# A change to a kernel

A Trainium2 kernel in raw Bass. Each change is traced through the code before it is run; then its result is given, and at the end why.

## The kernel

This version passes the check below. Parts that the changes do not touch are left out, as marked.

~~~python
import concourse.bass as bass
from concourse import mybir
from contextlib import ExitStack
def build(nc, x, pairs, edges, tails, mats_dram, rows_dram, bias_rows, cols, w_edge, out, N, E, F, FE):
    mats = list(mats_dram)
    fp32, bf16, fp16, i32 = mybir.dt.float32, mybir.dt.bfloat16, mybir.dt.float16, mybir.dt.int32
    ALU, ACT, AX = mybir.AluOpType, mybir.ActivationFunctionType, mybir.AxisListType
    P, U = 128, 8
    GE = P * U
    NG = -(-E // GE)
    NG += -NG % 4
    NT = NG * U
    FT, RT = E // P, E % P
    NPAD_E = NG * GE - E
    NB = -(-N // P)
    CB = 7
    assert NB % CB == 0 and F % 32 == 0 and F < P and RT
    NCH = NB // CB
    CW = CB * P
    NP = NB * P
    AW = NP + P
    MAXK = -(-N // P) + 1
# ... lines 23 to 28 stand in the diff
    KW = NB * WN
    EV = -(-VW // 4)
    assert N == NV * NVT * WN and NVT <= P and BW <= P and 2 * KW <= 512 and VW % 4 == 1 and E > P
# ... lines 32 to 38 left out
    with ctx:
        def sb(name, shape, dt=fp32):
            return ctx.enter_context(nc.sbuf_tensor(name, shape, dt))
        def pb(name, shape, dt=fp32):
            return ctx.enter_context(nc.psum_tensor(name, shape, dt))
# ... lines 44 to 50 stand in the diff
        ea6_dram = nc.dram_tensor("ea6_dram", (P, NG * 2 * KE), bf16, kind="Internal").ap()
        blocks_dram = nc.dram_tensor("blocks_dram", (NBLK, P, NB * P), bf16, kind="Internal").ap()
        parts_dram = nc.dram_tensor("parts_dram", (NP, 3 * F), bf16, kind="Internal").ap()
        idx_all = sb("idx_all", [P, NG, U], i32)
        dstrel = sb("dstrel", [P, NG, U])
        X = sb("X", [P, NB, F])
        TAB = sb("TAB", [P, NB, F])
# ... lines 58 to 69 left out
        ident = sb("ident", [P, P])
        identb = sb("identb", [P, P], bf16)
        iota0 = sb("iota0", [P, P])
        iotak = sb("iotak", [P, P])
        ones_row = sb("ones_row", [1, P])
# ... lines 75 to 77 left out
        base_row = sb("base_row", [1, NG])
        base_run = sb("base_run", [1, NG])
        basek_i = sb("basek_i", [1, NG], i32)
# ... lines 81 to 98 left out
        msq = sb("msq", [F, 1])
# ... lines 100 to 102 left out
        small = sb("small", [P, 64])
        work_all = sb("work_all", [P, 4 * CB * P])
        work = [work_all[:, i * CB * P:(i + 1) * CB * P] for i in range(4)]
        ARENA = 82272 // 4
# ... lines 107 to 140 left out
        second = Carve(0, 4 * ARENA)
        ea6 = second(NG * 2 * KE, bf16).rearrange("p (g c) -> p g c", c=2 * KE)
        w_all = second(NT).rearrange("p (g u) -> p g u", u=U)
        rows = [second(U * F).rearrange("p (u f) -> p u f", f=F) for i in range(4)]
# ... lines 145 to 151 stand in the diff
        srchot = [tail[:, t_at + i * 2 * P:t_at + (i + 1) * 2 * P].bitcast(bf16).rearrange("p (u n) -> p u n", n=P) for i in range(3)]
        t_at += 6 * P
        R = [tail[:, t_at:t_at + F], R1]
        t_at += F
        l_oh = tail[:, t_at:t_at + GE // 2].bitcast(bf16).rearrange("p (u n) -> p u n", n=P)
# ... lines 157 to 159 left out
        ps23 = pb("ps23", [P, 8, P])
        ps45 = pb("ps45", [P, 8, P])
        ps67 = pb("ps67", [P, 8, P])
# ... lines 163 to 171 left out
        def flat(ap):
            return ap.rearrange("p a b -> p (a b)")
        class Chain:
            def __init__(self, eng, semaphore, base, length):
                self.eng, self.sem, self.base, self.length, self.n = eng, semaphore, base, length, 0
            def __call__(self, ins):
                self.n += 1
                ins.then_inc(self.sem, 1)
                self.eng.wait_ge(self.sem, self.base + self.n)
            def done(self):
                assert self.n == self.length, (self.n, self.length)
# ... lines 183 to 186 left out
        tabf = TAB[:, :, :].rearrange("p b f -> p (b f)")
# ... lines 188 to 227 left out
        with nc.Block() as block:
            @block.vector
            def _(eng):
# ... lines 231 to 346 left out
            def _(eng):
# ... lines 348 to 358 left out
                eng.affine_select(out=ident[:, :], in_=ident[:, :], compare_op=ALU.not_equal, fill=1.0,
                                  base=0, pattern=[[-1, P]], channel_multiplier=1).then_inc(s_const, 1)
# ... lines 361 to 368 left out
                for sel, lo, hi in ((0, 0, 3 * CU), (1, 3 * CU, 5 * CU), (2, 5 * CU, 6 * CU)):
                    eng.affine_select(out=rowsel[:, sel:sel + 1], in_=rowsel[:, sel:sel + 1], compare_op=ALU.is_ge, fill=0.0,
                                      base=-lo, pattern=[[0, 1]], channel_multiplier=1).then_inc(s_sel, 1)
                    eng.wait_ge(s_sel, 2 * sel + 1)
                    eng.affine_select(out=rowsel[:, sel:sel + 1], in_=rowsel[:, sel:sel + 1], compare_op=ALU.is_ge, fill=0.0,
                                      base=hi - 1, pattern=[[0, 1]], channel_multiplier=-1).then_inc(s_sel, 1)
# ... lines 375 to 386 left out
            def _(eng):
# ... lines 388 to 414 left out
            def _(eng):
# ... lines 416 to 418 left out
                nc.tensor.transpose(ps01[0:NG, 4, :], gmax, ident[:, :]).then_inc(s_pe, 1)
                eng.wait_ge(s_dve, step["spread"])
                nc.tensor.matmul(ps23[:, 0, 0:NG], spread_in[0:NG, 0, :], ident[0:NG, 0:NG], start=True, stop=True)
                nc.tensor.matmul(ps23[:, 4, 0:NG], spread_in[0:NG, 1, :], ident[0:NG, 0:NG], start=True, stop=True).then_inc(s_pe, 1)
# ... lines 423 to 436 left out
                nc.tensor.matmul(ok_ps, ones_row[0:1, :], ok, start=True, stop=True).then_inc(s_pe, 1)
            @block.scalar
            def _(eng):
                eng.wait_ge(s_dve, step["first"])
                for v in range(NV):
                    if v:
                        eng.wait_ge(s_sign, v)
                    nc.scalar.activation(first_lt, first_f, ACT.Sign, bias=bound_lo[:, v:v + 1], scale=-1.0,
                                         accum_out=within[:, v:v + 1]).then_inc(s_sign, 1)
                eng.wait_ge(s_pad, 5)
                eng.wait_ge(s_ea, 32)
                for part, src4, after in ((0, ea_all, 0), (1, ea_rest, 1), (2, ea_rest, 2)):
                    if after:
                        eng.wait_ge(s_less, after)
                    for h in range(2):
                        nc.scalar.activation(ea_h[h][:, :, part, :], src4.rearrange("p g (h c) -> p g h c", h=2)[:, :, h, :],
                                             ACT.Copy).then_inc(s_act, 1)
                    eng.wait_ge(s_act, 2 * part + 2)
                for dest, part in ((3, 0), (4, 1), (5, 0)):
                    for h in range(2):
                        nc.scalar.activation(ea_h[h][:, :, dest, :], ea_h[h][:, :, part, :], ACT.Copy).then_inc(s_act, 2)
                eng.wait_ge(s_pe, 3)
                nc.scalar.activation(flat(bias_all[:, :, :]), flat(ps45[:, 0:4, :])[:, 0:5 * F], ACT.Copy).then_inc(s_bias, 1)
# ... lines 460 to 465 stand in the diff
            return nc.vector.tensor_tensor(dest, offsets[:, :].unsqueeze(1).to_broadcast([P, U, P]),
                                           dstrel[:, bass.ds(g, 1), :].rearrange("p a u -> p (a u)").unsqueeze(2).to_broadcast([P, U, P]),
                                           ALU.is_equal)
        def start_pass(link):
            link(nc.vector.tensor_scalar(basek_i[0:1, :], base_run[0:1, :], float(NP), None, ALU.min))
        def end_pass(link):
            link(nc.vector.tensor_scalar(base_run[0:1, :], base_run[0:1, :], float(P), None, ALU.add))
            link(nc.vector.tensor_scalar(iotak[:, :], iotak[:, :], float(P), None, ALU.add))
# ... lines 474 to 478 left out
        def accumulate(eng, target, g, ps):
            at = eng.value_load(basek_i[0:1, bass.ds(g, 1)], min_val=0, max_val=NP)
# ... lines 481 to 550 left out
        with nc.Block() as block:
            @block.sync
            def _(eng):
# ... lines 554 to 595 left out
            def _(eng):
# ... lines 597 to 607 left out
                def low(n):
# ... lines 609 to 657 left out
            def _(eng):
# ... lines 659 to 755 left out
            def _(eng):
# ... lines 757 to 784 left out
                def into_nodes(n):
                    is_block, i = UNITS[n % NU]
                    if is_block:
                        at, wide = i * BW, BW
                    else:
                        at, wide = eng.value_load(gather_base[0:1, i:i + 1], min_val=0, max_val=NP), P
# ... lines 791 to 794 left out
                def stray_sums(r, n_next):
# ... lines 796 to 801 left out
                    with eng.Fori(0, S) as i:
# ... lines 803 to 808 left out
                        at = eng.value_load(basek_i[0:1, bass.ds(g, 1)], min_val=0, max_val=NP)
# ... lines 810 to 846 left out
                def first(r, c):
                    k = (r - 1) * NCH + c
                    b, t = slice(c * CB, (c + 1) * CB), tt3[c % 2]
                    base = {1: 0, 2: 3, 3: 1, 4: 3}
# ... lines 851 to 945 left out
            def _(eng):
# ... lines 947 to 1103 left out
        oh_ready, k_link = sem("oh_ready"), sem("k_link")
        eaT_ps, eaT_sb, er_ps = sem("eaT_ps"), sem("eaT_sb"), sem("er_ps")
# ... lines 1106 to 1113 left out
        ea_ps2 = ps01[0:KE, 0, :].bitcast(bf16).rearrange("p (h e) -> p h e", h=2)
# ... lines 1115 to 1134 left out
        with nc.Block() as block:
            @block.gpsimd
            def _(eng):
                K = passes(eng)
                with eng.Fori(0, K) as k:
                    for g in range(NG):
                        eng.wait_ge(summed, k * NG + g + 1)
                        eng.sem_inc(loop_gate, 1)
                        for u in range(U):
                            eng.indirect_dma_start(
                                out=rows[g % NROW][:, u, :], out_offset=None, in_=table[:, :],
                                in_offset=bass.IndirectOffsetOnAxis(ap=idx_all[:, g, u:u + 1], axis=0)).then_inc(gathered[g % NROW], 16)
            @block.scalar
            def _(eng):
# ... lines 1149 to 1155 stand in the diff
                            eng.wait_ge(nd_T, k * NCH + (g // 2 + 1))
# ... lines 1157 to 1164 stand in the diff
                                             bias=cvec("b_edge"), accum_out=erst[g % 2][:, 0:1]).then_inc(er_relu, 1)
                        eng.wait_ge(er_relu, n + 1)
                        nc.scalar.activation(big2[0:F, :], big[0:F, :], ACT.Square, accum_out=erst[g % 2][:, 1:2]).then_inc(er_stat, 1)
                for c in range(NCH):
                    stddev(eng, ttr[c % 2], s1r[c % 2], v1r[c % 2], c)
            @block.vector
            def _(eng):
                K = passes(eng)
# ... lines 1173 to 1231 left out
                def second(c):
                    link = Chain(eng, nd_link, min(4 * c + 6, 4 * NCH - 1), 1)
                    ln_second(eng, link, lambda j: X[:, c * CB + j, :], ttr[c % 2], s1r[c % 2], v1r[c % 2], c).then_inc(nd_out, 1)
# ... lines 1235 to 1240 left out
            def _(eng):
                K = passes(eng)
                eng.sem_inc(summed, 4)
                eng.sem_inc(eaT_ps, 2)
                eng.sem_inc(nd_mm, 1)
                nc.tensor.matmul(ps45[:, 0, 0:F], ones_row[0:1, :], bias("L2b"), start=True, stop=True).then_inc(nd_bias, 1)
                def node_sums(k, c):
# ... lines 1248 to 1253 left out
                    for j in range(CB):
                        last = nc.tensor.matmul(ps45[:, j, 0:F], xT[0:F, j * P:(j + 1) * P], mat("L2WaT"), start=True, stop=True)
                    last.then_inc(nd_mm, 1)
                def edge_rows(k, g):
                    n = k * NG + g
# ... lines 1259 to 1264 stand in the diff
                        last = nc.tensor.matmul(ps23[0:F, u, :], w6[:, u % UH, :], eaT[g % 2][:, u // UH, :], start=True, stop=True)
                    last.then_inc(er_ps, 1)
                def sums(k, g):
                    eng.wait_ge(oh_ready, k * NG + g + 1)
                    eng.wait_ge(acc_done, k * NG + g + 1)
                    eng.wait_ge(gathered[g % NROW], k * (NG // NROW * 16 * U) + (g // NROW + 1) * (16 * U))
                    for u in range(U):
# ... lines 1272 to 1281 stand in the diff
                eng.sem_inc(loop_gate, 1)
                for c in range(NCH):
# ... lines 1284 to 1307 left out
        def batch_stddev(eng, at, n):
            eng.wait_ge(bn_var, n + 1)
            nc.scalar.activation(bcol(at + 3), bcol(at + 3), ACT.Sqrt, bias=eps_col[0:F, 0:1]).then_inc(bn_sd, 1)
        bn_var = sem("bn_var")
        def edge_constants(engine, eng):
            if engine == "scalar":
                batch_stddev(eng, 0, 0)
            if engine == "tensor":
                eng.wait_ge(bn_link, BN_LINKS + 4)
                nc.tensor.matmul(ps23[0:1, 0, 0:F], bcol(1), mat("Wfeat"), start=True, stop=True).then_inc(bn_pe, 1)
# ... lines 1318 to 1332 left out
        qst3 = [t[:, :].bitcast(bf16)[:, 0:CB * 3 * F].rearrange("p (b c) -> p b c", c=3 * F) for t in (big, big3)]
        qf = rows[0][:, :, :].rearrange("p u f -> p (u f)")[:, 0:CB * F].rearrange("p (b f) -> p b f", f=F)
        qpad = rows[1][:, :, :].rearrange("p u f -> p (u f)").bitcast(bf16)[:, 0:3 * F]
        nodes = [work[0][:, 0:CB * F].rearrange("p (b f) -> p b f", f=F), work[1][:, 0:CB * F].rearrange("p (b f) -> p b f", f=F)]
        nodesT = [work[2], work[3]]
        p_in, p_T, p_xT, p_mm, p_p, p_q = sem("p_in"), sem("p_T"), sem("p_xT"), sem("p_mm"), sem("p_p"), sem("p_q")
# ... lines 1339 to 1345 stand in the diff
                def load(c, r):
                    eng.wait_ge(p_T, c + 1)
                    eng.sem_inc(loop_gate, 1)
                    nc.scalar.activation(nodes[r], X[:, bass.ds(c * CB, CB), :], ACT.Copy).then_inc(p_in, 1)
                def copy_back(c, r):
                    eng.wait_ge(p_T, c + 3)
                    nc.scalar.activation(nodesT[r][0:F, :], ps01[0:F, 0:CB, :].rearrange("p b n -> p (b n)"), ACT.Copy).then_inc(p_xT, 1)
                def source_operands(c):
                    eng.wait_ge(p_pmm, c + 1)
                    eng.sem_inc(loop_gate, 1)
                    nc.scalar.activation(TAB[:, bass.ds(c * CB, CB), :], ps23[:, 0:CB, 0:F], ACT.Copy).then_inc(p_p, 1)
# ... lines 1357 to 1380 left out
            def _(eng):
# ... lines 1382 to 1390 left out
                def products(c, r):
                    eng.wait_ge(p_xT, c + 2)
                    eng.wait_ge(p_q, c + 1)
                    for j in range(CB):
                        last = nc.tensor.matmul(ps45[:, j, 0:F], nodesT[r][0:F, j * P:(j + 1) * P], mat("Wdst"), start=True, stop=True)
                    last.then_inc(p_qmm, 1)
                    eng.wait_ge(p_p, c + 1)
                    for j in range(CB):
                        last = nc.tensor.matmul(ps23[:, j, 0:F], nodesT[r][0:F, j * P:(j + 1) * P], mat("Wsrc"), start=True, stop=True)
                    last.then_inc(p_pmm, 1)
                    eng.wait_ge(p_r, c + 1)
                    nc.tensor.matmul(ps6[0:F, :], mat("Wnode"), nodesT[r][0:F, 0:4 * P], start=True, stop=True)
                    nc.tensor.matmul(ps7[0:F, 0:CW - 4 * P], mat("Wnode"), nodesT[r][0:F, 4 * P:CW], start=True, stop=True).then_inc(p_mm, 1)
                eng.wait_ge(bn_link, EDGE_LINKS)
                nc.tensor.matmul(ps45[:, 0, 0:F], ones_row[0:1, :], crow[0:1, :], start=True, stop=True).then_inc(p_crow, 1)
# ... lines 1406 to 1411 stand in the diff
                        transposes(c, r)
                        products(c - 1, 1 - r)
                products(NCH - 1, 0)
            @block.vector
            def _(eng):
                edge_constants("vector", eng)
                nc.vector.memset(qpad, 0.0).then_inc(p_pad, 1)
                nc.vector.memset(spare[F:F + 2, :], 1.0).then_inc(p_pad, 1)
                eng.wait_ge(p_crow, 1)
                nc.vector.tensor_copy(bias_bc[:, :], ps45[:, 0, 0:F]).then_inc(p_q, 1)
                eng.wait_ge(p_q, 1)
                def chunk(c, r, stores):
# ... lines 1424 to 1426 left out
                    link(nc.vector.tensor_tensor(qf, ps45[:, 0:CB, 0:F], bias_bc[:, :].unsqueeze(1).to_broadcast([P, CB, F]), ALU.add))
                    eng.sem_inc(p_q, 1)
                    eng.wait_ge(m_q[r], stores * 16 + 16)
                    link(nc.vector.tensor_copy(hi, qf))
                    link(nc.vector.tensor_tensor(qf, qf, hi, ALU.subtract))
                    link(nc.vector.tensor_copy(mid, qf))
# ... lines 1433 to 1438 stand in the diff
                    chunk(i * 2 + 2, 0, i + 1)
# ... lines 1440 to 1450 stand in the diff
                store(0, 0)
                with eng.Fori(0, NCH // 2) as i:
# ... lines 1453 to 1480 stand in the diff
                        for u in range(U):
                            eng.indirect_dma_start(
                                out=rows[g % NROW][:, u, :], out_offset=None, in_=table[:, :],
# ... lines 1484 to 1509 stand in the diff
                        wait("eaT", g)
                        nc.scalar.activation(eaT[r][:, :, :], ea_ps, ACT.Copy).then_inc(q["eaTs"], 1)
                    def features(g, r):
                        wait("er", g)
                        wait("pre", g - 1)
                        nc.scalar.activation(big[0:F, :], flat(ps01[0:F, :, :]), ACT.Relu, bias=cvec("b_edge")).then_inc(q["ers"], 1)
                    def messages(g, r):
                        wait("hs", g)
                        eng.wait_ge(summed, (k + K * PH) * NG + g + 3)
# ... lines 1519 to 1545 stand in the diff
                start_phase(link, aggT)
                link(nc.vector.memset(msq[:, :], 0.0))
                link.done()
                link = Chain(eng, bn_link, EDGE_LINKS, BN_LINKS + 2)
                link(nc.vector.tensor_reduce(bcol(15), rT[:, 0:N], AX.X, ALU.add))
                eng.wait_ge(f_stat, NCH)
# ... lines 1552 to 1565 stand in the diff
                    def hots(g, s, free=False):
# ... lines 1567 to 1579 stand in the diff
                        eng.wait_ge(gathered[g % NROW], (k + K * PH) * (NG // NROW * 16 * U) + (g // NROW + 1) * (16 * U))
                        nc.vector.tensor_tensor(hsum.rearrange("p (u f) -> p u f", f=F), ps23[:, :, 0:F], rows[g % NROW][:, :, :], ALU.add).then_inc(q["hs"], 1)
                    def accumulate_sums(g, r):
                        add = accumulate(eng, aggT, g, (ps6, ps7)[r][0:F, 0:P])
                        eng.wait_ge(summed, (k + K * PH) * NG + g + 5)
                        eng.wait_ge(acc_done, (k + K * PH) * NG + g + 2)
                        add().then_inc(acc_done, 1)
                        wait("msq", g - 1)
                        nc.vector.tensor_tensor(msq[:, :], msq[:, :], (ps6, ps7)[r][0:F, P:P + 1], ALU.add).then_inc(q["msq"], 1)
# ... lines 1589 to 1601 left out
                    for g in range(NG):
                        step(g)
# ... lines 1604 to 1615 stand in the diff
                        wait("eaTs", g - 1)
                        nc.tensor.transpose(ea_ps[:, 0, :], ea6[:, g, 0:KE], identb[:, :])
                        nc.tensor.transpose(ea_ps[:, 1, :], ea6[:, g, KE:2 * KE], identb[:, :]).then_inc(q["eaT"], 1)
                    def edge_features(g):
                        wait("eaTs", g)
                        wait("ers", g - 1)
# ... lines 1622 to 1643 stand in the diff
                        wait("relu", g)
                        wait("sq", g)
                        wait("msq", g - 2)
                        eng.wait_ge(acc_done, (k + K * PH) * NG + g + 1)
# ... lines 1648 to 1654 left out
                    def step(g):
                        if g + 1 < NG:
                            preact(g + 1, (g + 1) % 2, (g + 1) // 2)
                        if g + 2 < NG:
# ... lines 1659 to 1673 stand in the diff
                        step(g)
        f_link, f_in, f_T, f_out, f_dma, f_free, f_d = sem("f_link"), sem("f_in"), sem("f_T"), sem("f_out"), sem("f_dma"), sem("f_free"), sem("f_d")
# ... lines 1676 to 1680 left out
        part = [[tabw[0:F + 2 * n, (2 * r + n) * CW:(2 * r + n + 1) * CW] for n in range(2)] for r in range(2)]
# ... lines 1682 to 1684 left out
        with nc.Block() as block:
            @block.scalar
            def _(eng):
                batch_stddev(eng, 0, 2)
                def load(c, r):
                    eng.wait_ge(f_T, c + 1)
                    eng.sem_inc(loop_gate, 1)
                    nc.scalar.activation(part[r][0], aggT[:, bass.ds(c * CW, CW)], ACT.Copy)
                    nc.scalar.activation(part[r][1], spare[0:F + 2, bass.ds(c * CW, CW)], ACT.Copy).then_inc(f_in, 1)
                load(0, 0)
                with eng.Fori(0, NCH // 2) as i:
                    for d in range(2):
                        c, r = i * 2 + (1 + d), (1 + d) % 2
                        load(c, r)
                        stddev(eng, ttf[1 - r], s1r[1 - r], v1r[1 - r], c + (root0 - 1))
                stddev(eng, ttf[0], s1r[0], v1r[0], NCH - 1 + root0)
            @block.vector
            def _(eng):
# ... lines 1703 to 1725 left out
                def second(c, r, base):
                    link = Chain(eng, f_link, base, LAST)
                    eng.wait_ge(f_free, c + 1)
                    ln_second(eng, link, lambda j: ot[r][:, j, :], ttf[r], s1r[r], v1r[r], c + root0).then_inc(f_out, 1)
                    link.done()
# ... lines 1731 to 1738 left out
            def _(eng):
                eng.sem_inc(f_T, 2)
                eng.wait_ge(f_d, 1)
                nc.tensor.transpose(ps6[0:F + 2, 0:F], scale_cols, ident[0:F, 0:F]).then_inc(f_ext, 1)
                eng.wait_ge(f_d, 2)
                def product(c, r):
                    eng.wait_ge(f_in, c + 1)
                    eng.wait_ge(f_read, c + 1)
                    for j in range(CB):
                        a, b = (x[:, j * P:(j + 1) * P] for x in part[r])
                        nc.tensor.matmul(psA[r][:, j, 0:F], a, sums_scale, start=True, stop=False)
                        last = nc.tensor.matmul(psA[r][:, j, 0:F], b, nodes_scale, start=False, stop=True)
                    last.then_inc(f_T, 1)
                product(0, 0)
                with eng.Fori(0, NCH // 2) as i:
                    for d in range(2):
                        product(i * 2 + (1 + d), (1 + d) % 2)
            @block.sync
            def _(eng):
                eng.sem_inc(f_free, 2)
                def store(c, r):
                    eng.wait_ge(f_out, c + 3)
                    eng.dma_start(out[bass.ds(c * CW, CW), :].rearrange("(b p) f -> p b f", p=P), ot[r]).then_inc(f_dma, 16)
                    eng.wait_ge(f_dma, c * 16 + 16)
                    eng.sem_inc(f_free, 1)
                with eng.Fori(0, NCH // 2) as i:
                    for r in range(2):
                        store(i * 2 + r, r)
                eng.wait_ge(f_out, NCH + 2)
                o = (NCH - 1) * CW
                eng.dma_start(out[o:(NB - 1) * P, :].rearrange("(b p) f -> p b f", p=P), ot[0][:, 0:CB - 1, :]).then_inc(f_dma, 16)
                eng.dma_start(out[(NB - 1) * P:N, :], ot[0][0:N - (NB - 1) * P, CB - 1, :]).then_inc(f_dma, 16)
                eng.wait_ge(f_dma, 16 * (NCH + 1))
# ... lines 1772 to 1774 left out
def kernel(**inputs):
# ... lines 1776 to 1779 left out
    N, F = a["x"].shape
# ... lines 1781 to 1788 left out
    for part in ("edge", "node", "msg"):
        for kind in ("b", "g", "beta"):
# ... lines 1791 to 1793 left out
    def given(name, array):
        array = np.ascontiguousarray(array)
        arrays[f"in_{name}"] = array
        return nc.dram_tensor(f"in_{name}", array.shape, mybir.dt.from_np(array.dtype), kind="ExternalInput").ap()
    x = given("x", a["x"])
    P = 128
# ... lines 1800 to 1812 left out
~~~

## The check

Each version is built for the chip and then run in the instruction-level simulator with its race detector on. The run must end, and the outputs must be finite and agree with the reference within bounds. A version can fail by a data race, a semaphore race, a deadlock, NaN or inf, wrong values, a read of memory that it has not written, or a refusal by the build. The simulator fills memory that was never written with NaN and refuses most reads of bytes that still belong to an earlier tile.

## Change 1, to the kernel above

~~~diff
--- before.py
+++ after.py
@@ -23,6 +23,11 @@
     EPS = 1e-5
     FAR = 1.0e6
     MISS = 4096.0
+    QW, QSTEP = P // 3, 5
+    QK, QLAST = 3 * QW, QSTEP * (U - 1)
+    MAXQ = -(-N // QW) + 2
+    BIG = 16384.0
+    assert QLAST < QW and QLAST + QW <= P and MAXQ <= 2 * P and NP + QLAST < BIG / 2
     WN, VW = 5, 25
     NV, NVT = 10, N // (10 * WN)
     BW = VW * WN
@@ -44,7 +49,8 @@
         def sem(name):
             return ctx.enter_context(nc.semaphore(name))
         table = nc.dram_tensor("table", (NP, F), fp32, kind="Internal").ap()
-        qtable = nc.dram_tensor("qtable", (AW, 3 * F), bf16, kind="Internal").ap()
+        qtable = nc.dram_tensor("qtable", (NP + QW + P, 3 * F), bf16, kind="Internal").ap()
+        rel_dram = nc.dram_tensor("rel_dram", (NT, P), fp32, kind="Internal").ap()
         degrow = nc.dram_tensor("degrow", (NB, P), fp32, kind="Internal").ap()
         UH, PARTS = U // 2, 6
         KE = PARTS * UH * FE
@@ -145,7 +151,12 @@
         oh = [second(U * P).rearrange("p (u n) -> p u n", n=P) for i in range(2)]
         big, big2, big3 = second(GE), second(GE), second(GE)
         eaT = [second(2 * P, bf16)[0:KE, :].rearrange("p (h e) -> p h e", h=2) for i in range(2)]
-        qwin = [second(3 * F, bf16) for i in range(2)]
+        qwin = [second(U * F, bf16).rearrange("p (u f) -> p u f", f=F) for i in range(2)]
+        iota_x = second(P + QLAST)
+        u_step, third, k_col, off_t, off_g, t_max, t_min = [small[:, at:to] for at, to in
+                                                           ((40, 40 + U), (48, 49), (49, 50), (50, 51), (51, 52), (52, 53), (53, 54))]
+        s_max, s_min, low, low_off, far_max, count_f = [small[0:1, 54 + i:55 + i] for i in range(6)]
+        qk_i, qcnt = second(NG)[0:1, :].bitcast(i32), sb("qcnt", [1, 1], i32)
         tail = spare[:, NB * F:NP]
         iota_key = tail[:, 0:P].bitcast(fp16)
         t_at = P
@@ -460,6 +471,8 @@
                 eng.wait_ge(s_bias, 16 * len(bias_rows) + 1)
         def passes(eng):
             return eng.value_load(kcnt[0:1, 0:1], min_val=1, max_val=MAXK)
+        def target_passes(eng):
+            return eng.value_load(qcnt[0:1, 0:1], min_val=1, max_val=MAXQ)
         def strays(eng):
             return eng.value_load(scnt[0:1, 0:1], min_val=1, max_val=MAXK * NG)
         def one_hot(eng, dest, g, offsets):
@@ -1149,7 +1162,11 @@
                 K = passes(eng)
                 eng.sem_inc(eaT_sb, 1)
                 eng.sem_inc(er_stat, 1)
+                def edge_rows(k, g):
+                    eng.wait_ge(eaT_ps, k * NG + (g + 3))
+                    nc.scalar.activation(eaT[g % 2][:, :, :], ea_ps2, ACT.Copy).then_inc(eaT_sb, 1)
                 with eng.Fori(0, K) as k:
+                    edge_rows(k, 0)
                     for g in range(NG):
                         n = k * NG + g
                         if g % 2 == 0 and g // 2 < NCH:
@@ -1157,8 +1174,8 @@
                             eng.wait_ge(nd_mm, k * NCH + (g // 2 + 1))
                             eng.sem_inc(loop_gate, 1)
                             nc.scalar.activation(xT[0:F, :], ps45[0:F, 0:CB, :].rearrange("p b n -> p (b n)"), ACT.Copy).then_inc(nd_xT, 1)
-                        eng.wait_ge(eaT_ps, n + 3)
-                        nc.scalar.activation(eaT[g % 2][:, :, :], ea_ps2, ACT.Copy).then_inc(eaT_sb, 1)
+                        if g + 1 < NG:
+                            edge_rows(k, g + 1)
                         eng.wait_ge(er_ps, n + 1)
                         eng.wait_ge(est_done, n + 1)
                         nc.scalar.activation(big[0:F, :], ps23[0:F, :, :].rearrange("p u e -> p (u e)"), ACT.Relu,
@@ -1259,6 +1276,8 @@
                     eng.wait_ge(eaT_sb, n + 1)
                     nc.tensor.transpose(ea_ps2[:, 0, :], ea6[:, g, 0:KE], identb[:, :])
                     nc.tensor.transpose(ea_ps2[:, 1, :], ea6[:, g, KE:2 * KE], identb[:, :]).then_inc(eaT_ps, 1)
+                def edge_features(k, g):
+                    n = k * NG + g
                     eng.wait_ge(eaT_sb, n + 2)
                     eng.wait_ge(er_stat, n + 1)
                     for u in range(U):
@@ -1272,10 +1291,16 @@
                         last = nc.tensor.matmul(sum_ps[g % 2], rows[g % NROW][:, u, :], oh[g % 2][:, u, :], start=(u == 0), stop=(u == U - 1))
                     last.then_inc(summed, 1)
                 with eng.Fori(0, K) as k:
+                    edge_rows(k, 0)
+                    edge_rows(k, 1)
+                    edge_features(k, 0)
                     for g in range(NG):
                         if g % 2 == 0 and g // 2 < NCH:
                             node_sums(k, g // 2)
-                        edge_rows(k, g)
+                        if g + 2 < NG:
+                            edge_rows(k, g + 2)
+                        if g + 1 < NG:
+                            edge_features(k, g + 1)
                         sums(k, g)
                 eng.wait_ge(acc_done, K * NG + 2)
                 eng.wait_ge(er_stat, K * NG + 1)
@@ -1339,7 +1364,17 @@
         p_r, p_tab, p_pad, p_crow, p_link = sem("p_r"), sem("p_tab"), sem("p_pad"), sem("p_crow"), sem("p_link")
         p_split, p_qmm, p_pmm = sem("p_split"), sem("p_qmm"), sem("p_pmm")
         m_q = [sem("m_q0"), sem("m_q1")]
+        t_link, t_iota, t_pe, t_rel = sem("t_link"), sem("t_iota"), sem("t_pe"), sem("t_rel")
+        rel_rows = flat(oh[0])[:, 0:CB * P]
+        rel_far = flat(oh[1])[:, 0:NT]
+        third_i, third_f = big2[:, 0:QW].bitcast(i32), big2[:, QW:2 * QW]
+        steps_f = big2[0:1, P:3 * P]
+        FULL, REST = NT // P, NT % P
+        assert FULL + 1 == CB and REST % U == 0 and P % U == 0
         with nc.Block() as block:
+            @block.gpsimd
+            def _(eng):
+                eng.iota(third_i, pattern=[[3, QW]], base=3, channel_multiplier=-1).then_inc(t_iota, 1)
             @block.scalar
             def _(eng):
                 edge_constants("scalar", eng)
@@ -1406,6 +1441,16 @@
                 eng.sem_inc(p_xT, 1)
                 eng.sem_inc(p_r, 1)
                 transposes(0, 0)
+                eng.wait_ge(t_link, 2)
+                for c in range(FULL + 1):
+                    wide = P if c < FULL else REST
+                    last = nc.tensor.transpose(ps67[0:wide, c, :], flat(dstrel[:, :, :])[:, c * P:c * P + wide], ident[:, :])
+                last.then_inc(t_pe, 1)
+                eng.wait_ge(t_link, 5)
+                nc.tensor.transpose(ps45[0:1, CB, :], t_max, ident[:, :])
+                nc.tensor.transpose(ps23[0:1, CB, :], t_min, ident[:, :]).then_inc(t_pe, 1)
+                eng.wait_ge(t_link, 16)
+                nc.tensor.matmul(ps45[:, CB, 0:1], ones_row[0:1, :], low_off, start=True, stop=True).then_inc(t_pe, 1)
                 with eng.Fori(0, NCH // 2) as i:
                     for d in range(2):
                         c, r = i * 2 + (1 + d), (1 + d) % 2
@@ -1433,6 +1478,34 @@
                     link.done()
                     nc.vector.tensor_tensor(lo, qf, mid, ALU.subtract).then_inc(p_split, 1)
                     eng.wait_ge(p_split, c + 1)
+                tlink = Chain(eng, t_link, 0, 22)
+                tlink(nc.vector.tensor_scalar(u_step, iota0[:, 0:U], float(QSTEP), None, ALU.mult))
+                tlink(nc.vector.tensor_tensor(dstrel[:, :, :], dstrel[:, :, :], u_step.unsqueeze(1).to_broadcast([P, NG, U]), ALU.subtract))
+                tlink(nc.vector.scalar_tensor_tensor(out=rel_far, in0=flat(dstrel[:, :, :]), scalar=FAR / 2.0, in1=flat(dstrel[:, :, :]), op0=ALU.is_lt, op1=ALU.mult))
+                tlink(nc.vector.tensor_reduce(t_max, rel_far, AX.X, ALU.max))
+                tlink(nc.vector.tensor_reduce(t_min, flat(dstrel[:, :, :]), AX.X, ALU.min))
+                eng.wait_ge(t_pe, 1)
+                tlink(nc.vector.tensor_copy(rel_rows[:, 0:FULL * P], flat(ps67[:, 0:FULL, :])))
+                tlink(nc.vector.tensor_copy(rel_rows[0:REST, FULL * P:CB * P], ps67[0:REST, FULL, :]))
+                eng.wait_ge(t_pe, 2)
+                tlink(nc.vector.tensor_reduce(s_max, ps45[0:1, CB, :], AX.X, ALU.max))
+                tlink(nc.vector.tensor_reduce(s_min, ps23[0:1, CB, :], AX.X, ALU.min))
+                tlink(nc.vector.tensor_scalar(low, s_min, 0.0, None, ALU.is_lt))
+                tlink(nc.vector.tensor_scalar(far_max, s_max, float(P * QW), None, ALU.subtract))
+                tlink(nc.vector.tensor_scalar(steps_f[:, 0:P], iota0[0:1, :], float(QW), s_max, ALU.mult, ALU.is_le))
+                tlink(nc.vector.tensor_scalar(steps_f[:, P:2 * P], iota0[0:1, :], float(QW), far_max, ALU.mult, ALU.is_le))
+                tlink(nc.vector.tensor_reduce(count_f, steps_f, AX.X, ALU.add))
+                tlink(nc.vector.tensor_tensor(count_f, count_f, low, ALU.add))
+                tlink(nc.vector.tensor_scalar(low_off, low, -float(QW), None, ALU.mult))
+                tlink(nc.vector.tensor_scalar(count_f, count_f, 1.0, None, ALU.max))
+                tlink(nc.vector.tensor_copy(qcnt[0:1, :], count_f))
+                eng.wait_ge(t_iota, 1)
+                tlink(nc.vector.tensor_copy(third_f, third_i))
+                tlink(nc.vector.tensor_scalar(third_f, third_f, 0.0, None, ALU.is_le))
+                tlink(nc.vector.tensor_reduce(third, third_f, AX.X, ALU.add))
+                eng.wait_ge(t_pe, 3)
+                tlink(nc.vector.tensor_copy(off_t, ps45[:, CB, 0:1]))
+                tlink.done()
                 chunk(0, 0, 0)
                 with eng.Fori(0, NCH // 2) as i:
                     chunk(i * 2 + 1, 1, i)
@@ -1440,11 +1513,15 @@
             @block.sync
             def _(eng):
                 eng.wait_ge(p_pad, 2)
-                for r in range(2):
-                    eng.dma_start(qtable[NP + r * (P // 2):NP + (r + 1) * (P // 2), :], qpad[r * (P // 2):(r + 1) * (P // 2), :]).then_inc(m_q[r], 16)
+                eng.dma_start(qtable[0:QW, :], qpad[0:QW, :]).then_inc(m_q[0], 16)
+                eng.dma_start(qtable[NP + QW:NP + QW + P, :], qpad[:, :]).then_inc(m_q[1], 16)
+                eng.wait_ge(t_link, 7)
+                eng.dma_start(rel_dram[0:FULL * P, :].rearrange("(c p) e -> p c e", p=P),
+                              rel_rows[:, 0:FULL * P].rearrange("p (c e) -> p c e", e=P)).then_inc(t_rel, 16)
+                eng.dma_start(rel_dram[FULL * P:NT, :], rel_rows[0:REST, FULL * P:CB * P]).then_inc(t_rel, 16)
                 def store(c, r):
                     eng.wait_ge(p_split, c + 1)
-                    eng.dma_start(qtable[bass.ds(c * CW, CW), :].rearrange("(b p) f -> p b f", p=P), qst3[r]).then_inc(m_q[r], 16)
+                    eng.dma_start(qtable[bass.ds(c * CW + QW, CW), :].rearrange("(b p) f -> p b f", p=P), qst3[r]).then_inc(m_q[r], 16)
                     eng.wait_ge(p_p, c + 2)
                     eng.dma_start(table[bass.ds(c * CW, CW), :].rearrange("(b p) f -> p b f", p=P),
                                   TAB[:, bass.ds(c * CB, CB), :]).then_inc(p_tab, 16)
@@ -1453,28 +1530,30 @@
                     store(i * 2 + 1, 1)
                     store(i * 2 + 2, 0)
                 eng.wait_ge(p_tab, 16 * NCH)
+                eng.wait_ge(t_rel, 32)
                 eng.wait_ge(m_q[0], 16 * (NCH // 2 + 1) + 16)
                 eng.wait_ge(m_q[1], 16 * (NCH // 2) + 16)
         PH = 1
-        v_link = sem("v_link")
-        names = "oh ohb eaT eaTs ohT ohTs er ers pre hs relu sq msq".split()
+        q_link, q_step = sem("q_link"), sem("q_step")
+        names = "oh eaT eaTs ohTs er ers pre hs relu sq msq".split()
         q = {name: sem(f"q_{name}") for name in names}
         q_win = [sem("q_win0"), sem("q_win1")]
+        q_rel = sem("q_rel")
         q_pass, f_stat, f_deg = sem("q_pass"), sem("f_stat"), sem("f_deg")
         tabf = TAB[:, :, :].rearrange("p b f -> p (b f)")
         UF = U * F
         h32, hsum = [tabf[:, r * UF:(r + 1) * UF] for r in range(2)], big3[:, 0:UF]
         sqbuf = [work[1 + r][:, 0:UF].rearrange("p (u f) -> p u f", f=F) for r in range(2)]
         oh32 = [oh[0], oh[1], *(tabf[:, 2 * UF + i * GE:2 * UF + (i + 1) * GE].rearrange("p (u n) -> p u n", n=P) for i in range(2))]
-        ohb = [tabf[:, 2 * UF + 2 * GE:2 * UF + 3 * GE].bitcast(bf16)[:, r * GE:(r + 1) * GE].rearrange("p (u n) -> p u n", n=P) for r in range(2)]
-        ohT_sb = big2[:, :].bitcast(bf16)[:, 0:GE].rearrange("p (u e) -> p u e", e=P)
-        ohT_ps = ps45[:, 0:4, :].rearrange("p b n -> p (b n)").bitcast(bf16).rearrange("p (u e) -> p u e", e=P)
+        rel_row = tabf[0:QK, 2 * UF + 2 * GE:2 * UF + 3 * GE]
+        rel_own = work[0][:, 0:NT]
+        ohT = [big2[:, :].bitcast(bf16)[0:QK, r * GE:(r + 1) * GE].rearrange("p (u e) -> p u e", e=P) for r in range(2)]
         ea_ps = ps45[0:KE, 4, :].bitcast(bf16).rearrange("p (h e) -> p h e", h=2)
         with nc.Block() as block:
             @block.gpsimd
             def _(eng):
-                K = passes(eng)
-                with eng.Fori(0, K) as k:
+                K, KQ = passes(eng), target_passes(eng)
+                with eng.Fori(0, KQ) as k:
                     for g in range(NG):
                         eng.wait_ge(q["hs"], k * NG + max(g - 1, 2))
                         eng.sem_inc(loop_gate, 1)
@@ -1484,26 +1563,29 @@
                                 in_offset=bass.IndirectOffsetOnAxis(ap=idx_all[:, g, u:u + 1], axis=0)).then_inc(gathered[g % NROW], 16)
             @block.sync
             def _(eng):
-                K = passes(eng)
+                K, KQ = passes(eng), target_passes(eng)
                 eng.dma_start(spare[F:F + 1, 0:NP], degrow.rearrange("(a b) p -> a (b p)", a=1)).then_inc(f_deg, 16)
                 eng.wait_ge(f_deg, 16)
-                with eng.Fori(0, K) as k:
+                with eng.Fori(0, KQ) as k:
                     eng.wait_ge(q_pass, k + 1)
                     eng.sem_inc(loop_gate, 1)
                     for g in range(NG):
-                        at = eng.value_load(basek_i[0:1, g:g + 1], min_val=0, max_val=NP)
+                        eng.wait_ge(q["ohTs"], k * NG + g + 2)
+                        eng.dma_start(rel_row, rel_dram[g * U:(g + 1) * U, :].rearrange("(a u) e -> a (u e)", a=1).to_broadcast([QK, GE])).then_inc(q_rel, 16)
+                        at = eng.value_load(qk_i[0:1, g:g + 1], min_val=0, max_val=NP + QW)
                         eng.wait_ge(q["pre"], k * NG + g + 1)
-                        eng.dma_start(qwin[g % 2][:, :], qtable[bass.ds(at, P), :]).then_inc(q_win[g % 2], 16)
+                        for u in range(U):
+                            eng.dma_start(qwin[g % 2][0:QK, u, :], qtable[bass.ds(at + QSTEP * u, QW), :].rearrange("n (t f) -> (n t) f", f=F)).then_inc(q_win[g % 2], 16)
             @block.scalar
             def _(eng):
-                K = passes(eng)
+                K, KQ = passes(eng), target_passes(eng)
                 for c in range(NCH):
                     w = min(CW, N - c * CW)
                     nc.scalar.activation(work[1][0:F, 0:w], rT[:, c * CW:c * CW + w], ACT.Square, accum_out=bn[:, 16 + c:17 + c]).then_inc(f_stat, 1)
                     eng.wait_ge(f_stat, c + 1)
                 batch_stddev(eng, 8, 1)
                 eng.sem_inc(loop_gate, 1)
-                with eng.Fori(0, K) as k:
+                with eng.Fori(0, KQ) as k:
                     def wait(name, g):
                         eng.wait_ge(q[name], k * NG + g + 3)
                     def operands(g, r):
@@ -1519,27 +1601,20 @@
                         nc.scalar.activation(h32[r], hsum, ACT.Relu).then_inc(q["relu"], 1)
                         wait("relu", g)
                         nc.scalar.activation(flat(sqbuf[r]), h32[r], ACT.Square).then_inc(q["sq"], 1)
-                    def narrow_hots(g, s):
-                        wait("oh", g)
-                        wait("ohT", g - 2)
-                        nc.scalar.activation(flat(ohb[s % 2]), flat(oh32[s]), ACT.Copy).then_inc(q["ohb"], 1)
-                    narrow_hots(0, 0)
                     operands(0, 0)
                     operands(1, 1)
-                    narrow_hots(1, 1)
                     features(0, 0)
                     features(1, 1)
                     operands(2, 0)
                     for g in range(NG):
                         messages(g, g % 2)
                         if g + 2 < NG:
-                            narrow_hots(g + 2, (g + 2) % 4)
                             features(g + 2, g % 2)
                         if g + 3 < NG:
                             operands(g + 3, (g + 3) % 2)
             @block.vector
             def _(eng):
-                K = passes(eng)
+                K, KQ = passes(eng), target_passes(eng)
                 for name in names:
                     eng.sem_inc(q[name], 2)
                 link = Chain(eng, k_link, K * (PH * 4) + PH * 4, 4)
@@ -1552,14 +1627,22 @@
                 link(nc.vector.tensor_reduce(bcol(23), bn[:, 16:16 + NCH], AX.X, ALU.add))
                 batchnorm(eng, link, bcol(15), bcol(23), N, "g_node", "beta_node", 8, 1)
                 link.done()
-                with eng.Fori(0, K) as k:
-                    link = Chain(eng, k_link, k * 3 + (K * (PH * 4) + (PH * 4 + 4)), 3)
-                    start_pass(link)
-                    vlink = Chain(eng, v_link, k * 3, 3)
-                    vlink(nc.vector.tensor_scalar(flat(w_all[:, :, :]), flat(dstrel[:, :, :]), iotak[:, 0:1], 0.0, ALU.subtract, ALU.is_ge))
-                    vlink(nc.vector.tensor_scalar(work[0][:, 0:NG * U], flat(dstrel[:, :, :]), iotak[:, 0:1], float(P), ALU.subtract, ALU.is_lt))
-                    vlink(nc.vector.tensor_tensor(flat(w_all[:, :, :]), flat(w_all[:, :, :]), work[0][:, 0:NG * U], ALU.mult))
-                    vlink.done()
+                with eng.Fori(0, KQ) as k:
+                    link = Chain(eng, q_link, k * 12, 12)
+                    link(nc.vector.tensor_scalar(off_g, off_t, 0.0, None, ALU.max))
+                    link(nc.vector.tensor_scalar(iota_x[:, 0:P], iota0[:, :], off_g, -QLAST - BIG, ALU.add, ALU.add))
+                    link(nc.vector.tensor_scalar(iota_x[:, P:P + QLAST], iota0[:, 0:QLAST], off_g, P - QLAST - BIG, ALU.add, ALU.add))
+                    link(nc.vector.tensor_tensor(k_col, third, off_t, ALU.add))
+                    link(nc.vector.tensor_scalar(base_run[0:1, :], base_row[0:1, :], off_g[0:1, :], float(NP), ALU.add, ALU.min))
+                    link(nc.vector.tensor_copy(basek_i[0:1, :], base_run[0:1, :]))
+                    link(nc.vector.tensor_scalar(base_run[0:1, :], base_row[0:1, :], off_t[0:1, :], float(NP), ALU.add, ALU.min))
+                    link(nc.vector.tensor_scalar(qk_i[0:1, :], base_run[0:1, :], float(QW), None, ALU.add))
+                    edges_t, flags = flat(dstrel[:, :, :]), flat(w_all[:, :, :])
+                    link(nc.vector.tensor_scalar(flags, edges_t, off_t, 0.0, ALU.subtract, ALU.is_ge))
+                    link(nc.vector.tensor_scalar(rel_own, edges_t, off_t, float(QW), ALU.subtract, ALU.is_lt))
+                    link(nc.vector.tensor_tensor(flags, flags, rel_own, ALU.mult))
+                    link(nc.vector.scalar_tensor_tensor(out=rel_own, in0=flags, scalar=-BIG, in1=edges_t, op0=ALU.mult, op1=ALU.add))
+                    link.done()
                     eng.sem_inc(q_pass, 1)
                     def wait(name, g):
                         eng.wait_ge(q[name], k * NG + g + 3)
@@ -1567,13 +1650,13 @@
                         if not free:
                             eng.wait_ge(summed, (k + K * PH) * NG + (g + 1))
                         for u in range(U):
-                            last = nc.vector.tensor_scalar(oh32[s][:, u, :], iotak[:, :], dstrel[:, g, u:u + 1],
-                                                           None, ALU.is_equal)
+                            last = nc.vector.tensor_scalar(oh32[s][:, u, :], iota_x[:, QLAST - QSTEP * u:QLAST - QSTEP * u + P],
+                                                           rel_own[:, g * U + u:g * U + u + 1], None, ALU.is_equal)
                         last.then_inc(q["oh"], 1)
                     def transposed(g, r):
-                        wait("ohT", g)
-                        wait("pre", g - 1)
-                        nc.vector.tensor_copy(flat(ohT_sb), flat(ohT_ps)).then_inc(q["ohTs"], 1)
+                        eng.wait_ge(q_rel, k * (NG * 16) + 16 * (g + 1))
+                        wait("pre", g - 2)
+                        nc.vector.tensor_scalar(flat(ohT[r]), rel_row, k_col[0:QK, :], None, ALU.is_equal).then_inc(q["ohTs"], 1)
                     def add_rows(g):
                         wait("pre", g)
                         wait("relu", g - 1)
@@ -1604,12 +1687,12 @@
                     accumulate_sums(NG - 1, 1)
                     eng.wait_ge(acc_done, (k + K * PH) * NG + (NG + 2))
                     wait("msq", NG - 1)
-                    end_pass(link)
-                    link.done()
+                    nc.vector.tensor_scalar(off_t, off_t, float(QW), None, ALU.add).then_inc(q_step, 1)
+                    eng.wait_ge(q_step, k + 1)
             @block.tensor
             def _(eng):
-                K = passes(eng)
-                with eng.Fori(0, K) as k:
+                K, KQ = passes(eng), target_passes(eng)
+                with eng.Fori(0, KQ) as k:
                     def wait(name, g):
                         eng.wait_ge(q[name], k * NG + g + 3)
                     def edge_rows(g):
@@ -1622,22 +1705,14 @@
                         for u in range(U):
                             last = nc.tensor.matmul(ps01[0:F, u, :], w6[:, u % UH, :], eaT[g % 2][:, u // UH, :], start=True, stop=True)
                         last.then_inc(q["er"], 1)
-                    def turned_hots(g):
-                        wait("ohb", g)
-                        wait("ohTs", g - 1)
-                        for u in range(U):
-                            last = nc.tensor.transpose(ohT_ps[:, u, :], ohb[g % 2][:, u, :], identb[:, :])
-                        last.then_inc(q["ohT"], 1)
                     def preact(g, r, half):
                         wait("ers", g)
                         wait("ohTs", g)
                         wait("hs", g - 1)
-                        eng.wait_ge(q_win[r], (k * (NG // 2) + half) * 16 + 16)
+                        eng.wait_ge(q_win[r], (k * (NG // 2) + half) * (16 * U) + 16 * U)
                         for u in range(U):
                             nc.tensor.matmul(ps23[:, u, 0:F], big[0:F, u * P:(u + 1) * P], mat("Wfeat"), start=True, stop=False)
-                            for part in range(3):
-                                last = nc.tensor.matmul(ps23[:, u, 0:F], ohT_sb[:, u, :], qwin[r][:, part * F:(part + 1) * F],
-                                                        start=False, stop=part == 2)
+                            last = nc.tensor.matmul(ps23[:, u, 0:F], ohT[r][:, u, :], qwin[r][0:QK, u, :], start=False, stop=True)
                         last.then_inc(q["pre"], 1)
                     def sums(g, s):
                         r = s % 2
@@ -1659,15 +1734,11 @@
                             edge_features(g + 2)
                         if g + 3 < NG:
                             edge_rows(g + 3)
-                        if g + 2 < NG:
-                            turned_hots(g + 2)
                         sums(g, g % 4)
                     edge_rows(0)
-                    turned_hots(0)
                     edge_rows(1)
                     edge_features(0)
                     preact(0, 0, 0)
-                    turned_hots(1)
                     edge_features(1)
                     edge_rows(2)
                     for g in range(NG):
~~~

### Trace

1. Hunks in order.
   - Constants: QW=42, QSTEP=5, QK=126, QLAST=35, BIG=16384, and an assert.
   - `qtable` grows to NP+QW+P rows; `rel_dram` is new.
   - `qwin` is reshaped; `iota_x`, columns 40..59 of `small`, `qk_i` and `qcnt` are new.
   - `target_passes` is new.
   - First loop: edge transposes, copies and features run one or two groups ahead (ps01, ps23, `eaT`, eaT_ps, eaT_sb).
   - Projection block: a 22-link chain on t_link, a gpsimd iota, PE transposes into ps67, ps45 and ps23, and DMAs to `rel_dram` and the shifted `qtable`.
   - Last loop: KQ passes, one-hot rows built by comparing a broadcast `rel_row`, eight window DMAs per group; the ohb and ohT stages are removed.

2. Sizes. `2 * KW <= 512`, NB%7==0 and N=250*NVT allow, for example, N=6250, NB=49, NP=6272, NCH=7. The `tabf` slices need 2*8F+3*1024 <= 49F, so F=96. `FULL + 1 == CB` is consistent with NG=100, NT=800, FULL=6, REST=32. These values are inferred, since the shapes are left out.

3. Does `second` overflow 82272 bytes? With FE=4 (KE=96): ea6 38400, w_all 3200, rows 12288, oh 8192, three bigs 12288, eaT 1024, qwin 3072, iota_x 672, qk_i 416. The sum is 79552, leaving 2720 bytes. FE=5 would already have overflowed before the change. It fits on these inferred numbers.

4. First loop, PE against scalar. eaT_ps starts at 2 and eaT_sb at 1. PE edge_rows(0) needs eaT_sb>=1. Scalar copies at eaT_ps>=3, making eaT_sb 2, so edge_rows(1) and features(0) (`n + 2`) proceed. In iteration 0 scalar does the node copy, then edge_rows(1) at eaT_ps>=4, making eaT_sb 3. That frees edge_rows(2).
   - `eaT[(g+1)%2]` was last read by features(g-1). Scalar waited `er_ps` for g-1 in its previous iteration, so the overwrite is ordered.
   - features(1) waits er_stat>=2, after scalar read ps23 for g=0.
   - Pass boundary: edge_rows(k+1,0) needs eaT_sb>=(k+1)*NG+1, which is all copies of pass k.
   - features(g+1) now stands before sums(g). It needs er_stat(g), which needs est_done from earlier groups. The vector order is left out, but the printed waits close no cycle.

5. t_link count: u_step 1, dstrel 2, rel_far 3, max 4, min 5, two copies 6–7, reductions 8–9, low 10, far_max 11, steps 12–13, count 14–15, low_off 16, max 17, qcnt 18, third 19–21, off_t 22. The declared 22 agrees. PE's waits at 2, 5 and 16 match dstrel, t_min and low_off; sync's wait at 7 matches the second copy. PE's t_pe increments precede each vector wait, so there is no cycle.

6. ps67 holds seven transposes. The first Wnode product can overwrite ps6/ps7 only after PE's `eng.wait_ge(t_link, 16)`, which covers links 6 and 7. ps23 block 7 is read at link 9, also before 16.

7. Is the read of `ps45[:, CB, 0:1]` at link 22 ordered with products(0)? PE proceeds after its third t_pe matmul. products(0) waits p_xT>=2 and p_q>=1, and p_q is already 1 from bias_bc. So matmuls into blocks 0..6 of ps45 are not ordered after link 22. Blocks 4..7 are one 2 KiB bank, while the bytes (column 0 of block 7) are disjoint. The Trainium skill's PSUM page says collisions go by bank × quadrant whatever the address, so the pair is a bank hazard.
   In time, PE must first run seven transposes and four bank-A matmuls after t_link 16, while vector has only links 17 to 22, on small operands. Actual overlap is improbable. start=True clears bits, not data, so off_t keeps its value.

8. Pass count. j from 0 to 255 with 42j<=max gives floor(max/42)+1, plus one if the minimum is negative. The minimum is >=-35 if relative destinations are nonnegative, so starting at -42 covers it. Pads are excluded by `is_lt` FAR/2. MAXQ=151<=256. `third`: counting 3(n+1)<=p gives floor(p/3).

9. One-hot columns. Slice value j is j-5u+off_g-BIG; a flagged edge is rel-5u-BIG; equality gives j=rel-off_g, at most 76. At off_t=-42, off_g=0 and rel is below 35. Unflagged values are >=-35, while the `iota_x` maximum is below -BIG/2 plus a small number, so no false match arises.

10. Target window. `qtable` row = node+42. Row at+5u+i is node base+off_t+5u+i, and partition 3i+t compares rel-5u with off_t+i; these agree. The deepest row read is below NP+119, inside NP+170. Rows 0..41, the stored NP rows and the 128 tail rows are all written. The two pad DMAs keep 16 on each m_q, as before, so `stores * 16 + 16` still holds.

11. `rel_row`. Transposed column c*128+m lands in rel_dram row g*8+u, element e, which matches the broadcast order. DMA g waits ohTs>=k*NG+g+2, so transposed(g-1) is done; q_rel never has two DMAs in flight. Its `tabf` span, 3584..4608, is within 4704 and beyond oh32[3]. rel_rows in oh[0] is drained by t_rel 32.

12. ohT and qwin are double. transposed(g) waits pre for g-2; window DMA g waits `k * NG + g + 1`, also pre(g-2). q_win grows 128 per use, and preact waits for the whole 128 before the next generation starts. The `r` passed to transposed is in a left-out call; preact uses g%2.

13. Removed waits: ohb and ohT guarded only ohb and ohT_ps, which are gone. hots still waits `summed`. The q_link count is 12, as declared. off_t is stepped on q_step and waited before the next pass. sync's loads of qk_i end before vector rewrites it, since msq(NG-1) follows preact(NG-1).

14. Remaining: the iota into big2 runs at block start beside edge_constants, whose body is left out, as are other users of `small` 40..59. Operands are legal: fp32 K=1 matmul, 126-partition bf16 operands, DMA source broadcast.

15. Weighing: counts, indices and byte orders close. The riskiest place is step 7's shared ps45 bank: bytes are disjoint and overlap is unlikely, but no line orders it. Byte-level ordering elsewhere is closed, `rel_row` by the ohTs and q_rel waits. The forecast is a pass, with a data race as the main alternative.

Verdict before the run: it passes the check (chance of passing: 66 in 100).

### Result

The version failed with a data race.

~~~text
PsumBankConflict: PSUM bank conflict (core 0): DVE READ(ps45) and the earlier PE WRITE(ps45) both use PSUM bank 5, partitions 0-31, and nothing orders them: the earlier instruction is PE instruction #12175 and engine DVE is only synchronized with PE instructions through #12161.
Prior Instruction I-34455 :  PE Matmult out=[dt.float32@ps45_set+768:[[1024, 128], [1, 96]]] in=[dt.float32@M_set+960:[[1152, 96], [1, 96]], dt.float32@work_all_set+2560:[[3584, 96], [1, 128]]] start_tensor_calc=True stop_tensor_calc=True tile_size=(128, 128) tile_position=(0, 0)  update:S[p_qmm]++1
Current Instruction I-34606 : DVE TensorCopy wait:S[t_pe]>=3 out=[dt.float32@small_set+50:[[64, 128], [1, 1]]] in=[dt.float32@ps45_set+896:[[1024, 128], [1, 1]]]  update:S[t_link]++1
~~~

## Trying a fix

Step 7 found this fault. The DVE read is link 22 at ps45 offset 896; the PE write is a Wsrc-free product at offset 768, block 6, counted by p_qmm. Both use bank 5, so PE must wait for t_link 22 before products(0).

~~~diff
--- before.py
+++ after.py
@@ -1452,4 +1452,5 @@
                 eng.wait_ge(t_link, 16)
                 nc.tensor.matmul(ps45[:, CB, 0:1], ones_row[0:1, :], low_off, start=True, stop=True).then_inc(t_pe, 1)
+                eng.wait_ge(t_link, 22)
                 with eng.Fori(0, NCH // 2) as i:
                     for d in range(2):
~~~

The new wait puts the copy into off_t before every later PE write to ps45. Links 17 to 22 need only t_pe 3, already issued by PE, and the gpsimd iota, so no cycle forms; 22 is the chain's final count, so no later increment disturbs the wait. No space is added. The main risk is a second fault in the last loop, whose order of calls is partly left out. Chance of passing: 77 in 100.

The patched version passed the check.

The run confirms that waiting for `t_link` 22 closes the race; the patched version was not run on a chip. The patch cures the fault and keeps the whole change. It orders a little more than the rule asks: the next `transposes` and the `Wdst` matmuls of blocks 0..3 now wait too, though a wait before block 4 would do. "Wsrc-free product" is loose for `mat("Wdst")`, and "must wait ... before products(0)" is too strong for the same reason.

## Why change 1 failed

The deciding rule is in the message and on the Trainium skill's PSUM page: engines are kept apart by bank × quadrant, not by bytes. Before the change, Vector's one printed read of `ps45` ahead of the chunks was the `bias_bc` copy, and `eng.wait_ge(p_q, c + 1)` in `products` covered it. That copy comes before the new chain, so the same wait does not reach its last link. On a chip, overlapping accesses raise `PSUM_COLLISION` and can return wrong data to the reader.

The trace in hindsight. Step 7 found the exact pair, the bank and the missing order, then talked it down: "Actual overlap is improbable". Step 15 repeated this and forecast a pass. Two things were assumed: that disjoint bytes soften the hazard, although the page cited in step 7 goes by bank × quadrant, and that timing counts as protection, although the message judges the pair by order alone: "nothing orders them".

The timing estimate was also unsupported, since no durations were computed for either engine.

Step 6 rightly closed links 6, 7 and 9 through `eng.wait_ge(t_link, 16)`; link 22 is the read that this wait cannot cover. The total in step 5 holds on recount. Step 2's "N=250*NVT" is wrong: `N == NV * NVT * WN` with NV 10 and WN 5 gives 50*NVT. Its example N=6250 still fits, with NVT=125, so no later count changes. The patched version passed, so the run showed no second fault.

To carry over. When a change parks a small result in a spare block of a PSUM tensor, find the waits that order its writer and its reader against every other engine's access to that bank and quadrant. If one is missing, count it as a race, however unlikely the overlap looks and however disjoint the bytes.
